# A change to a kernel

A Trainium2 kernel in raw Bass. Each change is traced through the code before it is run; then its result is given, and at the end why.

## The inputs

The reference program's inputs, by name, type and shape:

~~~text
x: float32 [4, 256, 128]
ctx_1024: float32 [4, 1601, 128]
L0_attn_Wq: float32 [128, 128]
L0_attn_bq: float32 [128]
L0_attn_Wk: float32 [128, 128]
L0_attn_bk: float32 [128]
L0_attn_Wv: float32 [128, 128]
L0_attn_bv: float32 [128]
L0_attn_rel_emb: float32 [16, 511]
L0_xattn_hW: float32 [128, 128]
L0_xattn_hb: float32 [128]
L0_xattn_cW: float32 [128, 128]
L0_xattn_cb: float32 [128]
L0_xattn_qW: float32 [128, 128]
L0_xattn_qb: float32 [128]
L0_xattn_kW: float32 [128, 128]
L0_xattn_kb: float32 [128]
L0_xattn_vW: float32 [128, 128]
L0_xattn_vb: float32 [128]
L0_xattn_oW: float32 [128, 128]
L0_xattn_ob: float32 [128]
L0_ffn_centroids: float32 [8, 128]
L0_ffn_ln_g: float32 [8, 128]
L0_ffn_ln_b: float32 [8, 128]
L0_ffn_W1: float32 [8, 128, 512]
L0_ffn_b1: float32 [8, 512]
L0_ffn_W2: float32 [8, 512, 128]
L0_ffn_b2: float32 [8, 128]
L1_attn_w_qkv: float32 [3072, 128]
L1_attn_w_out: float32 [128, 1024]
L1_attn_ln_w: float32 [128]
L1_attn_ln_b: float32 [128]
L1_xattn_Wq: float32 [128, 128]
L1_xattn_Wk: float32 [128, 128]
L1_xattn_Wv: float32 [128, 128]
L1_xattn_Wo: float32 [128, 128]
L1_ffn_Wqkv: float32 [6, 128, 3072]
L1_ffn_q_scale: float32 [6, 64]
L1_ffn_k_scale: float32 [6, 64]
L1_ffn_Wo: float32 [6, 1024, 128]
L1_ffn_ln_g: float32 [6, 128]
L1_ffn_ln_b: float32 [6, 128]
L1_ffn_W1: float32 [6, 128, 682]
L1_ffn_b1: float32 [6, 682]
L1_ffn_W2: float32 [6, 341, 128]
L1_ffn_b2: float32 [6, 128]
~~~

## The kernel

This version passes the check below. Parts that the changes do not touch are left out, as marked.

~~~python
from contextlib import ExitStack
import concourse.bass as bass
from concourse import mybir
F32 = mybir.dt.float32
BF16 = mybir.dt.bfloat16
ACT = mybir.ActivationFunctionType
ALU = mybir.AluOpType
AXX = mybir.AxisListType.X
P = 128
T = 1024
HC = 512
NB = 4
# ... lines 13 to 19 left out
XSCALE = 1.0 / float(P) ** 0.5
# ... lines 21 to 23 left out
CH = NH * DH // P
DEPTH, WIN = 6, 32
GI = 341
GT = 3
# ... lines 28 to 32 left out
L_G, L_B, L_B2, L_B1A, L_B1G = 0, 1, 2, 3, 6
NLV = 9
C_ID, C_MEAN, C_BLK, C_HM, C_PR, C_MD, C_MF, C_ROT = 0, 128, 256, 384, 400, 432, 560, 880
NCST = C_ROT + 4 * 2 * DH
def ln_steps(name, exact):
    return [f"{name}.{s}" for s in ["mean", "xc", "sq", "var", "rs"] + ["rc"] * exact + ["out"]]
def pairs(name, what):
    return [f"{name}.{w}{e}" for w in what for e in ("", "e")]
CHAIN = (ln_steps("A", True) + pairs("A", "qkv") + [f"A.{w}{j}" for j in range(2) for w in ("rc", "on", "ot", "res")]
         + ln_steps("B", True) + pairs("B", "hquws") + ["B.core"] + pairs("B", "cvo")
         + ln_steps("C", True) + ln_steps("C2", False) + ["C.addx"]
         + ["C.lg", "C.mx", "C.eq", "C.pr", "C.m2", "C.oh"] + [f"C.{w}{e}" for e in range(NE) for w in ("bc", "be")]
         + ["C.core"]
         + ln_steps("D", False) + ln_steps("D2", False) + ["D.addx", "D.aff"]
         + ln_steps("E", False) + pairs("E", "qw") + ["E.core"] + pairs("E", "vo")
         + ln_steps("F", False))
AT = {n: i for i, n in enumerate(CHAIN)}
LAYER = (["shift", "v", "core", "wo", "woe", "shift2"] + ln_steps("f", False) + ["aff", "ffn", "w2", "w2e"])
LAT = {n: i for i, n in enumerate(LAYER)}
def decoder(nc, xT, cst, vec, wa, rel, ctxT, ctxN, wb, cen, we1, we2, wd, we, lvec, wfq, scl, wfo, wf1, wf2, out):
    with ExitStack() as ctx:
        def sb(name, cols, dt=F32):
            return ctx.enter_context(nc.sbuf_tensor(name, [P, cols], dt))
        def sem(name):
            return ctx.enter_context(nc.semaphore(name))
        X, XC, SQ, RS, XN, XI = (sb(n, T) for n in ("X", "XC", "SQ", "RS", "XN", "XI"))
        CST = sb("CST", NCST)
        VEC = sb("VEC", NVEC)
        LV = sb("LV", NLV)
# ... lines 62 to 65 left out
        small = sb("small", 256)
# ... lines 67 to 70 left out
        MOE = sb("MOE", 2 * NE * FF)
        REL = sb("REL", AH * 3 * P)
# ... lines 73 to 124 left out
        OHT = small[:, 192:224].bitcast(BF16).rearrange("p (h a e) -> p h a e", h=2, e=NE)
# ... lines 126 to 157 left out
        HF3 = REL[:, CH * HC + 4 * P:CH * HC + 4 * P + GT * HC].rearrange("p (n t) -> p n t", n=GT)
# ... lines 159 to 165 left out
        GF3 = GF.rearrange("p (n t) -> p n t", n=GT)
# ... lines 167 to 170 left out
        WF1 = MOE[:, 6144:6144 + 2 * GI]
        WF2 = MOE[:, 6144 + 2 * GI:6144 + 2 * GI + GT * P].rearrange("p (j d) -> p j d", j=GT)
        LQ6 = MOE[:, 3072:3072 + DEPTH * 4 * DH]
        PS = [ctx.enter_context(nc.psum_tensor(f"ps{i}", [P, 512], F32)) for i in range(2)]
        PQ = ctx.enter_context(nc.psum_tensor("pq", [P, 4, 512], F32))
        PR = [ctx.enter_context(nc.psum_tensor(f"pr{i}", [P, 512], F32)) for i in range(2)]
        half = [sem("half0"), sem("half1")]
# ... lines 178 to 184 left out
        d_p, d_va, d_vd, d_s, d_mx, d_sub, d_e, d_t, d_pt, d_o, d_rc, d_on, d_wo, d_res, d_one = (
            sem(f"d_{n}") for n in "p va vd s mx sub e t pt o rc on wo res one".split())
        f_lv, f_tab, f_qp, f_sq, f_red, f_nrm, f_gd, f_rc1, f_t2, f_t1, f_add, f_km, f_v, f_va, f_cp, f_qt, f_ke = (
            sem(f"f_{n}") for n in "lv tab qp sq red nrm gd rc1 t2 t1 add km v va cp qt ke".split())
        f_s, f_mx, f_sub, f_e, f_t, f_pt, f_o, f_rc, f_on, f_g, f_a, f_ge, f_hh = (
            sem(f"f_{n}") for n in "s mx sub e t pt o rc on g a ge hh".split())
        ld_lv, ld_fq, ld_fo, ld_f1 = (sem(f"ld_{n}") for n in "lv fq fo f1".split())
# ... lines 192 to 209 left out
        def ln_pe(pe, name, src, halves=HALVES, turn=turn):
            for h in halves:
                turn(pe, h, f"{name}.mean")
                nc.tensor.matmul(PS[h][:, :], mean_w, at(src, h), start=True, stop=True).then_inc(half[h], 1)
            for h in halves:
                turn(pe, h, f"{name}.var")
                nc.tensor.matmul(PS[h][:, :], mean_w, SQ[:, cols(h)], start=True, stop=True).then_inc(half[h], 1)
        def ln_act(act, name, exact, halves=HALVES, turn=turn):
            for h in halves:
                turn(act, h, f"{name}.sq")
                nc.scalar.activation(SQ[:, cols(h)], XC[:, cols(h)], ACT.Square).then_inc(half[h], 1)
            for h in halves:
                turn(act, h, f"{name}.rs")
                nc.scalar.activation(RS[:, cols(h)], PS[h][:, :], ACT.Sqrt if exact else ACT.Abs_reciprocal_sqrt,
                                     bias=eps_ap).then_inc(half[h], 1)
        def ln_dve(dve, name, src, dst, exact, halves=HALVES, turn=turn):
            for h in halves:
                turn(dve, h, f"{name}.xc")
                nc.vector.tensor_tensor(XC[:, cols(h)], at(src, h), PS[h][:, :], ALU.subtract).then_inc(half[h], 1)
# ... lines 229 to 235 left out
        eps_ap = small[:, 255:256]
        def proj_pe(pe, name, w, src):
            for h in HALVES:
                turn(pe, h, name)
                nc.tensor.matmul(PS[h][:, :], w, src[:, cols(h)], start=True, stop=True).then_inc(half[h], 1)
        def bias_act(act, name, dst, col):
            for h in HALVES:
                turn(act, h, name)
                if col is None:
                    ins = nc.scalar.activation(dst[:, cols(h)], PS[h][:, :], ACT.Copy)
                else:
                    ins = nc.scalar.activation(dst[:, cols(h)], PS[h][:, :], ACT.Identity, bias=VEC[:, col:col + 1])
                ins.then_inc(half[h], 1)
        def add_dve(dve, name, dst, col, other):
            for h in HALVES:
                turn(dve, h, name)
                if col is None:
                    ins = nc.vector.tensor_tensor(dst[:, cols(h)], PS[h][:, :], other[:, cols(h)], ALU.add)
                else:
                    ins = nc.vector.scalar_tensor_tensor(dst[:, cols(h)], PS[h][:, :], VEC[:, col:col + 1],
                                                         other[:, cols(h)], ALU.add, ALU.add)
                ins.then_inc(half[h], 1)
        def x_pe(pe, k, W):
            name = ("B", "E")[k]
            def scores(t):
                b, h = t // 2, t // 4
                n = 8 * k + t
                if t % 4 == 0:
                    turn(pe, h, f"{name}.core")
# ... lines 265 to 271 left out
            def weigh(t):
                b, h, n = t // 2, t // 4, 8 * k + t
                pe.wait_ge(x_e, n + 1)
                def transposed(g):
# ... lines 276 to 280 left out
                    for j in range(4 * g, min(4 * g + 4, KT)):
                        rows = P if j < KT - 1 else KLAST
                        last = nc.tensor.transpose(PR[g % 2][0:rows, (j % 4) * P:(j % 4 + 1) * P],
                                                   PX3[:, t % 2, j * P:j * P + rows], ident)
                    last.then_inc(x_t, 1)
                def product(g):
# ... lines 287 to 292 left out
                    for j in range(4 * g, min(4 * g + 4, KT)):
                        rows = P if j < KT - 1 else KLAST
                        last = nc.tensor.matmul(PS[h][:, 0:P], PTX4[0:rows, t % 2, j, :], CN4[0:rows, b, j, :],
# ... lines 296 to 305 left out
            def turn_over(t):
                pe.wait_ge(x_on, 8 * k + t + 1)
                nc.tensor.transpose(PS[t // 4][:, P:2 * P], ONX3[:, t % 2, :], ident).then_inc(x_ot, 1)
# ... lines 309 to 317 left out
        def x_act(act, k):
            def take(u):
                act.wait_ge(x_ot, 8 * k + u + 1)
                nc.scalar.activation(XA[:, u * P:(u + 1) * P], PS[u // 4][:, P:2 * P], ACT.Copy).then_inc(x_at, 1)
            for t in range(9):
                if t >= 2:
                    take(t - 2)
                if t:
                    n = 8 * k + t - 1
                    for g in range(3):
# ... lines 328 to 330 left out
                        nc.scalar.activation(PTX4[:, (t - 1) % 2, 4 * g:4 * g + 4, :],
                                             PR[g % 2][:, :].rearrange("p (j q) -> p j q", q=P), ACT.Copy).then_inc(x_pta, 1)
                if t < 8:
# ... lines 334 to 337 left out
                    nc.scalar.activation(PX3[:, t % 2, :], PQ[:, :, :].rearrange("p a b -> p (a b)")[:, 0:SK], ACT.Exp,
                                         bias=small[:, 16 + t:17 + t], scale=XSCALE,
                                         accum_out=small[:, 24 + t:25 + t]).then_inc(x_e, 1)
            take(7)
        def x_dve(dve, k):
            for t in range(9):
                if t < 8:
                    n = 8 * k + t
                    dve.wait_ge(x_s, n + 1)
                    nc.vector.tensor_reduce(small[:, t:t + 1], PQ[:, :, :].rearrange("p a b -> p (a b)")[:, 0:SK],
                                            AXX, ALU.max, negate=True).then_inc(x_mx, 1)
                    dve.wait_ge(x_mx, n + 1)
                    nc.vector.tensor_tensor(small[:, 8 + t:9 + t], small[:, t:t + 1], small[:, 40 + t:41 + t],
                                            ALU.subtract).then_inc(x_nb1, 1)
                    dve.wait_ge(x_nb1, n + 1)
                    nc.vector.tensor_scalar(small[:, 16 + t:17 + t], small[:, 8 + t:9 + t], small[:, 40 + t:41 + t],
                                            XSCALE, ALU.add, ALU.mult).then_inc(x_nb2, 1)
                if t:
                    n, u = 8 * k + t - 1, t - 1
                    dve.wait_ge(x_t, 4 * n + 4)
                    if n >= 2:
                        dve.wait_ge(x_o, n - 1)
                    nc.vector.tensor_copy(PTX4[0:KLAST, u % 2, 12, :], PR[1][0:KLAST, 0:P]).then_inc(x_ptd, 1)
                    dve.wait_ge(x_e, n + 1)
                    nc.vector.reciprocal(small[:, 32 + u:33 + u], small[:, 24 + u:25 + u]).then_inc(x_rc, 1)
                    dve.wait_ge(x_rc, n + 1)
                    dve.wait_ge(x_o, n + 1)
                    if n >= 2:
                        dve.wait_ge(x_ot, n - 1)
                    nc.vector.tensor_scalar(ONX3[:, u % 2, :], PS[u // 4][:, 0:P], small[:, 32 + u:33 + u], None,
                                            ALU.mult).then_inc(x_on, 1)
        def PFS(n):
            return PF3[:, n, :].rearrange("p (q k) -> p q k", q=2)[:, :, 0:SEGF]
        F_BASE = len(CHAIN)
# ... lines 372 to 385 stand in the diff
            def tail_of(p, layer):
                def between(slot):
                    for name in TAIL[kind].get(slot, ()):
                        tail(name, p, layer)
                return between
            with eng.Fori(0, DEPTH - 1) as layer:
                core(0, layer)
                project(1, layer, tail_of(0, layer))
                core(1, layer)
                project(0, layer + 1, tail_of(1, layer))
            core(0, DEPTH - 1)
            project(1, DEPTH - 1, tail_of(0, DEPTH - 1))
            core(1, DEPTH - 1)
            for slot in range(SLOTS):
                tail_of(1, DEPTH - 1)(slot)
        @block.sync
        def _(sp):
            sp.dma_start(X[:, :], xT).then_inc(ld_x, 16)
            sp.dma_start(CST[:, :], cst).then_inc(ld_c, 16)
            sp.dma_start(W_A[:, :], wa).then_inc(ld_a, 16)
# ... lines 406 to 416 left out
            sp.wait_ge(half[1], AT["B.mean"])
            sp.dma_start(REL[:, 0:3 * NH * DH + CH * P], wd).then_inc(ld_d, 16)
            sp.dma_start(LV6[:, :].rearrange("p (l n) -> p l n", l=DEPTH), lvec.rearrange("l p n -> p l n")).then_inc(ld_lv, 16)
            for h in HALVES:
                sp.wait_ge(half[h], AT["C.core"] + 1)
# ... lines 422 to 424 left out
            sp.dma_start(WF1, wf1[0, :, :]).then_inc(ld_f1, 16)
            sp.dma_start(WF2, wf2[0, :, :].rearrange("p (j d) -> p j d", j=GT)).then_inc(ld_f1, 16)
            with sp.Fori(0, DEPTH - 1) as layer:
                fturn(sp, 1, layer, "core")
                sp.dma_start(WFQ, wfq[layer + 1, :, :]).then_inc(ld_fq, 16)
                fturn(sp, 1, layer, "woe")
                sp.dma_start(WFO, wfo[layer + 1, :, :].rearrange("p (c d) -> p c d", c=CH)).then_inc(ld_fo, 16)
                fturn(sp, 1, layer, "w2e")
                sp.dma_start(WF1, wf1[layer + 1, :, :]).then_inc(ld_f1, 16)
# ... lines 434 to 439 left out
        def _(pool):
# ... lines 441 to 449 left out
            def f_project(p, layer, between):
                base = layer * 32 + 16 * p
                def normalise(n):
                    k = KN3[:, n, :].rearrange("p (h k) -> p h k", k=DH)
                    if n % 2 == 0:
                        pool.wait_ge(f_rc1, layer * 4 + (2 * p + n // 2 + 1))
                        pool.wait_ge(f_add, base + (8 * (n // 2) + 6))
                    nc.gpsimd.tensor_tensor(k, k, NRC[:, 0, n, :].unsqueeze(2).to_broadcast([P, NH, DH]), ALU.mult).then_inc(f_km, 1)
                for v in range(SLOTS):
                    n, w, c, i = slot_of(v)
                    if w < 2:
                        t2 = T2F3[:, i % 2, :]
                        if (w, c) == ON_POOL:
                            m = layer * 8 + (4 * p + n + 1)
                            pool.wait_ge(f_cp, m)
                            pool.wait_ge(f_tab, layer + 1)
                            nc.gpsimd.tensor_tensor(t2.rearrange("p (h k) -> p h k", k=DH), t2.rearrange("p (h k) -> p h k", k=DH),
                                                    TABF[:, 1, n % 2, :].unsqueeze(1).to_broadcast([P, 8, DH]), ALU.mult).then_inc(f_t2, 1)
                            pool.wait_ge(f_t2, m)
                        dst = (KN3, QN3)[w][:, n, c * 512:(c + 1) * 512]
# ... lines 470 to 476 stand in the diff
        @block.tensor
        def _(pe):
            pe.wait_ge(ld_x, 16)
            pe.wait_ge(ld_c, 16)
            ln_pe(pe, "A", X)
            pe.wait_ge(ld_a, 16)
            proj_pe(pe, "A.q", W_A[:, 0:P], XN)
            proj_pe(pe, "A.k", W_A[:, P:2 * P], XN)
            for h in HALVES:
                turn(pe, h, "A.v")
                for t in range(4):
                    last = nc.tensor.matmul(PS[h][:, t * P:(t + 1) * P], XN[:, h * HC + t * P:h * HC + (t + 1) * P],
                                            W_A[:, 2 * P:3 * P], start=True, stop=True)
                last.then_inc(half[h], 1)
            def a_scores(u):
                b, hp, q = u // 16, u // 2 % 8, u % 2
                if u % 16 == 0:
                    pe.wait_ge(half[b // 2], AT["A.ve"] + 1)
                    pe.wait_ge(a_km, b + 1)
# ... lines 496 to 499 left out
            def a_transpose(u):
# ... lines 501 to 503 left out
                for i in range(2):
                    for k in range(2):
                        last = nc.tensor.transpose(PR[u % 2][:, (2 * i + k) * P:(2 * i + k + 1) * P],
# ... lines 507 to 520 left out
            def a_out(b):
                turn(pe, b // 2, f"A.ot{b % 2}")
                for q in range(2):
                    last = nc.tensor.transpose(PS[b // 2][:, q * P:(q + 1) * P], ON_A[:, b % 2, q, :], ident)
# ... lines 525 to 542 left out
            for h in HALVES:
                turn(pe, h, "B.s")
                for t in range(4):
                    c = h * HC + t * P
                    nc.tensor.matmul(PS[h][:, t:t + 1], XQ[:, c:c + P], VEC[:, V_KB:V_KB + 1], start=True, stop=False)
                    last = nc.tensor.matmul(PS[h][:, t:t + 1], XU[:, c:c + P], VEC[:, V_CB:V_CB + 1], start=False, stop=True)
# ... lines 549 to 558 left out
            for h in HALVES:
                turn(pe, h, "C.lg")
                for t in range(4):
                    last = nc.tensor.matmul(PS[h][:, t * NE:(t + 1) * NE], XN[:, h * HC + t * P:h * HC + (t + 1) * P],
                                            CEN[:, :], start=True, stop=True)
                last.then_inc(half[h], 1)
            for e in range(NE):
                for h in HALVES:
                    turn(pe, h, f"C.bc{e}")
                    for t in range(4):
                        last = nc.tensor.matmul(PS[h][:, t * P:(t + 1) * P], OHT[:, h, t, e:e + 1].to_broadcast([P, P]),
                                                IDB[:, :], start=True, stop=True)
                    last.then_inc(half[h], 1)
            def w2(u):
# ... lines 573 to 576 left out
                for j in range(FT):
                    last = nc.tensor.matmul(PR[u % 2][:, :], W2M[:, e, j, :], HM4[:, u % 2, j, :], start=(j == 0), stop=(j == FT - 1))
                last.then_inc(c_y, 1)
            for u in range(2 * NE):
# ... lines 581 to 586 left out
                if u:
                    w2(u - 1)
            w2(2 * NE - 1)
# ... lines 590 to 592 left out
            def d_project(g):
                if g == 0:
                    for h in HALVES:
                        turn(pe, h, "E.mean")
# ... lines 597 to 614 left out
            for u in range(32 + 5):
# ... lines 616 to 630 left out
                if 0 <= u - 1 < 32:
# ... lines 632 to 636 left out
                    for i in range(4):
                        last = nc.tensor.transpose(PR[job % 2][:, i * P:(i + 1) * P], PD4[:, v % 2, i, :], ident)
                    last.then_inc(d_t, 1)
                if 0 <= u - 2 < 32:
# ... lines 641 to 644 left out
                    for i in range(4):
                        last = nc.tensor.matmul(PS[v % 2][:, i * (DH + 1):(i + 1) * (DH + 1)], PTD4[:, v % 2, i, :],
                                                VD4[:, v // 4 % 4, 2 * (4 * (v % 4 // 2) + i) + v % 2, :], start=True, stop=True)
                    last.then_inc(d_o, 1)
                if 6 <= u < 36 and u % 4 >= 2:
# ... lines 650 to 653 left out
                    for i in range(4):
                        c = 4 * g + i
                        last = nc.tensor.transpose(PR[job % 2][:, i * P:(i + 1) * P], OD3[:, n % 2, c * P:(c + 1) * P], ident)
# ... lines 657 to 660 left out
                    if n >= 2:
                        pe.wait_ge(d_res, n - 1)
                    for h in (d_va, d_vd):
                        pe.wait_ge(h, 6 * (min(u, 31) // 8 + 1))
                    for c in range(CH):
                        last = nc.tensor.matmul(PQ[:, 2 + n % 2, 0:P], WDO[:, c, :], OTD3[:, c, :], start=(c == 0), stop=(c == CH - 1))
                    last.then_inc(d_wo, 1)
            pe.wait_ge(d_res, 8)
            ln_pe(pe, "E", X)
            pe.wait_ge(ld_e, 16)
            proj_pe(pe, "E.q", W_E[:, 0:P], XN)
            proj_pe(pe, "E.w", W_E[:, P:2 * P], XQ)
            x_pe(pe, 1, XW)
            proj_pe(pe, "E.v", W_E[:, 2 * P:3 * P], XA)
            proj_pe(pe, "E.o", W_E[:, 3 * P:4 * P], XI)
            ln_pe(pe, "F", X)
            def f_project(p, layer, between):
                fturn(pe, p, layer, "v")
                pe.wait_ge(ld_fq, layer * 16 + 32)
# ... lines 680 to 692 stand in the diff
                    between(v)
            def f_core(p, layer):
                base = layer * 64 + 32 * p
                jbase = layer * 96 + 48 * p
                kbase = layer * 32 + 16 * p
                pe.wait_ge(f_va, layer * 16 + (8 * p + 8))
# ... lines 699 to 708 stand in the diff
                    last.then_inc(f_qt, 1)
                transpose_qk(0)
                for u in range(32 + 4):
                    if u < 32:
                        k = u // 2
                        if u % 2 == 0 and k + 1 < 16:
                            transpose_qk(k + 1)
                        pe.wait_ge(f_ke, kbase + (k + 1))
                        if u >= 2:
                            pe.wait_ge(f_sub, base + (u - 1))
                        nc.tensor.matmul(PQ[:, u % 2, 0:2 * SEGF], IDB[:, :], MFB[:, :], start=True, stop=False)
                        for q in range(2):
                            last = nc.tensor.matmul(PQ[:, u % 2, q * SEGF:(q + 1) * SEGF], QTF3[:, k % 2, q * P:(q + 1) * P],
                                                    KPF4[:, k % 2, u % 2, q * P:q * P + SEGF], start=False, stop=(q == 1))
                        last.then_inc(f_s, 1)
                    if 0 <= u - 2 < 32:
                        v = u - 2
                        job = f_job["p", v]
                        pe.wait_ge(f_e, base + (v + 1))
                        if job >= 2:
                            pe.wait_ge(f_pt, jbase + (job - 1))
                        for i in range(3):
                            last = nc.tensor.transpose(PR[job % 2][:, i * P:(i + 1) * P],
# ... lines 732 to 745 left out
                    if u >= 5 and u % 2 == 1:
                        k = (u - 4) // 2
                        job = f_job["o", k]
                        pe.wait_ge(f_on, kbase + (k + 1))
                        pe.wait_ge(f_pt, jbase + (job - 1))
                        for q in range(2):
                            last = nc.tensor.transpose(PR[job % 2][:, q * P:(q + 1) * P], ONF[:, k % 2, q, :], ident)
                        last.then_inc(f_t, 1)
            def f_tail(name, p, layer):
                xs = XSF[:, cols(p)]
                if name == "wo":
                    fturn(pe, p, layer, "wo")
                    pe.wait_ge(f_pt, layer * 96 + (48 * p + 48))
                    pe.wait_ge(ld_fo, layer * 16 + 16)
                    for c in range(CH):
                        last = nc.tensor.matmul(PS[p][:, :], WFO[:, c, :], OTF[:, c, :], start=(c == 0), stop=(c == CH - 1))
                    last.then_inc(half[p], 1)
                elif name in ("f.mean", "f.var"):
                    fturn(pe, p, layer, name)
                    src = xs if name == "f.mean" else SQ[:, cols(p)]
                    nc.tensor.matmul(PS[p][:, :], mean_w, src, start=True, stop=True).then_inc(half[p], 1)
# ... lines 767 to 779 stand in the diff
                        m = min(P, GI - i * P)
                        last = nc.tensor.matmul(PS[p][:, :], WF2[0:m, i, :], HF3[0:m, i, :], start=(i == 0), stop=(i == GT - 1))
                    last.then_inc(half[p], 1)
            local_layers(pe, "pe", f_project, f_core, f_tail)
        @block.scalar
        def _(act):
            act.wait_ge(cast, 2)
            ln_act(act, "A", True)
            act.wait_ge(ld_v, 16)
            bias_act(act, "A.ke", KA, V_BK)
            bias_act(act, "A.ve", VA, None)
            for u in range(64):
                q = u % 2
                act.wait_ge(a_ns, u + 1)
                if u >= 2:
                    act.wait_ge(a_t, u - 1)
                for i in range(2):
                    h = 2 * (u // 2 % 8) + i
                    c = 64 + (u // 16 % 2) * 32 + q * AH + h
                    last = nc.scalar.activation(PA4[:, u % 2, i, :], NS4[:, u % 2, i, :], ACT.Exp, scale=-1.0,
                                                bias=small[:, 240 + 2 * (u % 4) + i:241 + 2 * (u % 4) + i],
                                                accum_out=small[:, c:c + 1])
# ... lines 802 to 811 left out
            for e in range(NE):
                for h in HALVES:
                    turn(act, h, f"C.be{e}")
                    nc.scalar.activation(OH[:, e, cols(h)], PS[h][:, :], ACT.Copy).then_inc(half[h], 1)
            for u in range(2 * NE):
                for j in range(FT):
# ... lines 818 to 821 left out
                    nc.scalar.activation(HM4[:, u % 2, j, :], PQ[:, j, :], ACT.Relu, bias=VEC[:, k:k + 1]).then_inc(c_r, 1)
# ... lines 823 to 835 left out
            for u in range(32 + 4):
                if u < 32 and u % 8 == 0:
                    d_evac(u // 8)
                if 0 <= u - 1 < 32:
# ... lines 840 to 844 left out
                    nc.scalar.activation(PTD4[:, v % 2, :, :], PR[job % 2][:, :].rearrange("p (i q) -> p i q", i=4),
# ... lines 846 to 849 left out
                if u >= 6 and u % 4 >= 2:
# ... lines 851 to 855 left out
                    nc.scalar.activation(OTD3[:, 4 * g:4 * g + 4, :], PR[job % 2][:, :].rearrange("p (i q) -> p i q", i=4),
# ... lines 857 to 863 left out
            def f_project(p, layer, between):
                base = layer * 32 + 16 * p
                def norms(j):
                    act.wait_ge(f_red, base + 8 * (j + 1))
                    nc.scalar.activation(NRM[:, :, 2 * j:2 * j + 2, :], NSQ[:, :, 2 * j:2 * j + 2, :], ACT.Sqrt).then_inc(f_nrm, 1)
                for v in range(SLOTS):
                    n, w, c, i = slot_of(v)
                    if w == 2:
                        act.wait_ge(f_v, layer * 16 + (8 * p + i + 1))
                        nc.scalar.activation(VF4[:, n, 8 * c:8 * c + 8, 0:DH], PQ[:, v % 4, :].rearrange("p (h k) -> p h k", k=DH),
                                             ACT.Copy).then_inc(f_va, 1)
                    else:
                        act.wait_ge(f_qp, base + (i + 1))
                        if i >= 2:
                            act.wait_ge(f_red, base + (i - 1))
                        nc.scalar.activation(SQF3[:, i % 2, :], PQ[:, v % 4, :], ACT.Square).then_inc(f_sq, 1)
                        if (w, c) == ON_POOL:
                            act.wait_ge(f_add, base + (i - 1))
                            nc.scalar.activation(T2F3[:, i % 2, :].rearrange("p (h s k) -> p h s k", s=2, k=DH // 2),
                                                 PQ[:, v % 4, :].rearrange("p (h s k) -> p h s k", s=2, k=DH // 2)[:, :, ::-1, :],
# ... lines 884 to 891 stand in the diff
                kbase = layer * 32 + 16 * p
                def take_qk(k):
                    act.wait_ge(f_qt, kbase + (k + 1))
                    if k >= 2:
                        act.wait_ge(f_s, base + (2 * k - 2))
                    nc.scalar.activation(QTF3[:, k % 2, :], PS[p][:, 0:SEQ], ACT.Copy)
                    for r in range(2):
                        rows = slice(64 * r, 64 * r + 64)
                        last = nc.scalar.activation(KPF4[rows, k % 2, r, WIN:WIN + SEQ], PS[p][rows, SEQ:2 * SEQ], ACT.Copy)
                    last.then_inc(f_ke, 1)
                take_qk(0)
                for u in range(32 + 4):
                    if u < 32 and u % 2 == 0 and u // 2 + 1 < 16:
                        take_qk(u // 2 + 1)
                    if 0 <= u - 2 < 32:
                        v = u - 2
                        job = f_job["p", v]
                        act.wait_ge(f_t, jbase + (job + 1))
                        if v >= 2:
                            act.wait_ge(f_o, base + (v - 1))
                        nc.scalar.activation(PTF4[:, v % 2, :, :], PR[job % 2][:, 0:3 * P].rearrange("p (i q) -> p i q", i=3),
                                             ACT.Copy).then_inc(f_pt, 1)
                    if u < 32:
                        act.wait_ge(f_sub, base + (u + 1))
                        nc.scalar.activation(PFS(u % 3), PFS(u % 3), ACT.Exp, scale=QK_SCALE).then_inc(f_e, 1)
                    if u >= 5 and u % 2 == 1:
                        k = (u - 4) // 2
                        job = f_job["o", k]
                        act.wait_ge(f_t, jbase + (job + 1))
                        nc.scalar.activation(OTF[:, k % 8, (k // 8) * SEQ:(k // 8 + 1) * SEQ], PR[job % 2][:, 0:SEQ],
                                             ACT.Copy).then_inc(f_pt, 1)
            def f_tail(name, p, layer):
                if name == "f.sq":
                    fturn(act, p, layer, name)
                    nc.scalar.activation(SQ[:, cols(p)], XC[:, cols(p)], ACT.Square).then_inc(half[p], 1)
                elif name == "f.rs":
                    fturn(act, p, layer, name)
                    nc.scalar.activation(RS[:, cols(p)], PS[p][:, :], ACT.Abs_reciprocal_sqrt, bias=eps_ap).then_inc(half[p], 1)
                elif name.startswith("ffn"):
# ... lines 931 to 937 stand in the diff
            dve.wait_ge(ld_c, 16)
            nc.vector.tensor_copy(IDB[:, :], ident).then_inc(cast, 1)
            nc.vector.memset(small[:, 224:256], EPS).then_inc(cast, 1)
            nc.vector.memset(small[:, 0:192], 0.0).then_inc(cast, 1)
            nc.vector.tensor_copy(MDB[:, :], CST[:, C_MD:C_MD + P]).then_inc(cast, 1)
            nc.vector.tensor_copy(MFB[:, :], CST[:, C_MF:C_MF + 2 * SEGF]).then_inc(cast, 1)
            dve.wait_ge(cast, 3)
            ln_dve(dve, "A", X, XN, True)
            dve.wait_ge(ld_v, 16)
            for h in HALVES:
                turn(dve, h, "A.qe")
                nc.vector.tensor_scalar(QA[:, cols(h)], PS[h][:, :], VEC[:, V_BQ:V_BQ + 1], ADK ** -0.5,
                                        ALU.add, ALU.mult).then_inc(half[h], 1)
            dve.wait_ge(ld_rel, 16)
            def a_out(b):
                h, j = b // 2, b % 2
                r = small[:, 128 + 32 * j:160 + 32 * j]
                turn(dve, h, f"A.rc{j}")
                dve.wait_ge(a_e, 16 * (b + 1))
                nc.vector.reciprocal(r, small[:, 64 + 32 * j:96 + 32 * j]).then_inc(half[h], 1)
# ... lines 958 to 962 left out
            def a_residual(b):
# ... lines 964 to 966 left out
                nc.vector.scalar_tensor_tensor(x, PS[h][:, 0:SEQ], VEC[:, V_BV:V_BV + 1], x, ALU.add, ALU.add).then_inc(half[h], 1)
            for u in range(64 + 2):
                if u < 64:
# ... lines 970 to 973 left out
                    for i in range(2):
                        h = 2 * (u // 2 % 8) + i
                        last = nc.vector.tensor_tensor_reduce(
                            out=NS4[:, u % 2, i, :], in0=PQ[:, u % 2, i * SEQ:(i + 1) * SEQ],
                            in1=rel3[:, h, P - q * P:P - q * P + SEQ], scale=-1.0, scalar=BIG,
                            op0=ALU.add, op1=ALU.min, accum_out=small[:, 240 + 2 * (u % 4) + i:241 + 2 * (u % 4) + i])
                    last.then_inc(a_ns, 1)
                if u >= 1 and u - 1 < 64:
# ... lines 982 to 985 left out
                    nc.vector.tensor_copy(PTA4[:, v % 2, :, :], PR[v % 2][:, :].rearrange("p (j q) -> p j q", j=4)).then_inc(a_pt, 1)
# ... lines 987 to 993 left out
            for h in HALVES:
                turn(dve, h, "B.se")
                nc.vector.tensor_copy(small[:, 40 + 4 * h:44 + 4 * h], PS[h][:, 0:4]).then_inc(half[h], 1)
            x_dve(dve, 0)
            for h in HALVES:
                turn(dve, h, "B.core")
                dve.wait_ge(x_at, 4 * (h + 1))
                nc.vector.memset(small[:, 48 + h:49 + h], 0.0).then_inc(half[h], 1)
# ... lines 1002 to 1008 left out
            for h in HALVES:
                lg = small[:, 64 + 32 * h:96 + 32 * h].rearrange("p (a e) -> p a e", e=NE)
                mx = small[:, 128 + 8 * h:132 + 8 * h]
                m2 = small[:, 132 + 8 * h:136 + 8 * h]
                ps = PS[h][:, 0:32].rearrange("p (a e) -> p a e", e=NE)
# ... lines 1014 to 1023 left out
            def expert_in(u):
                e, h = u // 2, u % 2
                if u < 2:
                    dve.wait_ge(half[h], AT["C.core"])
# ... lines 1028 to 1033 left out
            for u in range(2 * NE):
# ... lines 1035 to 1040 left out
                nc.vector.scalar_tensor_tensor(YE3[:, u % 2, :], PR[u % 2][:, :], VEC[:, V_EB2 + e:V_EB2 + e + 1],
# ... lines 1042 to 1044 left out
            for h in HALVES:
                dve.wait_ge(c_acc, 2 * NE)
                turn(dve, h, "C.core")
                nc.vector.memset(small[:, 48 + h:49 + h], 0.0).then_inc(half[h], 1)
# ... lines 1049 to 1053 left out
            for h in HALVES:
                turn(dve, h, "D.aff")
# ... lines 1056 to 1068 left out
            for u in range(32 + 5):
                if u < 32:
                    if u % 8 == 0:
                        d_evac(u // 8)
                    mx = small[:, 64 + 4 * (u % 2):68 + 4 * (u % 2)]
# ... lines 1074 to 1081 left out
                if 0 <= u - 2 < 32:
                    v = u - 2
                    n = v // 4
                    rc = small[:, 72 + 4 * (v % 2):76 + 4 * (v % 2)]
                    o4 = PS[v % 2][:, 0:4 * (DH + 1)].rearrange("p (i k) -> p i k", i=4)
# ... lines 1087 to 1100 left out
            nc.vector.memset(small[:, 40:48], 0.0).then_inc(cast, 1)
            dve.wait_ge(cast, 6)
            x_dve(dve, 1)
            for h in HALVES:
                turn(dve, h, "E.core")
                dve.wait_ge(x_at, 8 + 4 * (h + 1))
                nc.vector.memset(small[:, 48 + h:49 + h], 0.0).then_inc(half[h], 1)
# ... lines 1108 to 1115 left out
            def shift(p):
                y, xs = (z[:, cols(p)].rearrange("p (j t) -> p j t", j=2) for z in (YF, XSF))
                nc.vector.tensor_copy(xs[0:64], y[0:64])
                nc.vector.memset(xs[64:128, :, 0:1], 0.0)
                return nc.vector.tensor_copy(xs[64:128, :, 1:SEQ], y[64:128, :, 0:SEQ - 1])
            def f_project(p, layer, between):
                base = layer * 32 + 16 * p
                fturn(dve, p, layer, "shift")
                shift(p).then_inc(half[p], 1)
                if p == 0:
                    dve.wait_ge(f_add, base)
# ... lines 1127 to 1130 left out
                def inverse(j):
                    m = layer * 4 + (2 * p + j + 1)
                    nrm = NRM[:, :, 2 * j:2 * j + 2, :]
                    dve.wait_ge(f_nrm, m)
                    nc.vector.tensor_scalar(nrm, nrm, 1e-12, None, ALU.max).then_inc(f_gd, 1)
                    dve.wait_ge(f_gd, m)
                    nc.vector.reciprocal(NRC[:, :, 2 * j:2 * j + 2, :], nrm).then_inc(f_rc1, 1)
                for v in range(SLOTS):
                    n, w, c, i = slot_of(v)
                    if w < 2:
                        raw = PQ[:, v % 4, :]
                        t1 = (KN3, QN3)[w][:, n, c * 512:(c + 1) * 512].rearrange("p (h k) -> p h k", k=DH)
                        dve.wait_ge(f_sq, base + (i + 1))
                        nc.vector.tensor_reduce(NSQ[:, w, n, 8 * c:8 * c + 8], SQF3[:, i % 2, :].rearrange("p (h k) -> p h k", k=DH),
                                                AXX, ALU.add).then_inc(f_red, 1)
                        if (w, c) == ON_POOL:
                            dve.wait_ge(f_cp, layer * 8 + (4 * p + n + 1))
                        else:
                            if i >= 2:
                                dve.wait_ge(f_add, base + (i - 1))
                            nc.vector.tensor_tensor(T2F3[:, i % 2, :].rearrange("p (h s k) -> p h s k", s=2, k=DH // 2),
                                                    raw.rearrange("p (h s k) -> p h s k", s=2, k=DH // 2)[:, :, ::-1, :],
                                                    TABF[:, 2 * (1 - w) + 1, n % 2, :].rearrange("p (s k) -> p s k", s=2).unsqueeze(1)
                                                    .to_broadcast([P, 8, 2, DH // 2]), ALU.mult)
                        nc.vector.tensor_tensor(t1, raw.rearrange("p (h k) -> p h k", k=DH),
                                                TABF[:, 2 * (1 - w), n % 2, :].unsqueeze(1).to_broadcast([P, 8, DH]),
# ... lines 1157 to 1172 stand in the diff
                        dve.wait_ge(f_s, base + (u + 1))
                        nc.vector.tensor_reduce(mx, s2, AXX, ALU.max).then_inc(f_mx, 1)
                        dve.wait_ge(f_mx, base + (u + 1))
                        if u >= 3:
                            dve.wait_ge(f_t, jbase + (f_job["p", u - 3] + 1))
                        for q in range(2):
                            last = nc.vector.tensor_scalar(PFS(u % 3)[:, q, :], s2[:, q, :], mx[:, q:q + 1],
                                                           NRC[:, 1, 2 * (u // 16) + q, u % 16:u % 16 + 1], ALU.subtract, ALU.mult)
                        last.then_inc(f_sub, 1)
                    if u >= 4 and u % 2 == 0 and u - 3 < 32:
                        k = (u - 3) // 2
                        rc = small[:, 72 + 4 * (k % 2):76 + 4 * (k % 2)]
                        o4 = PQ[:, 2 + k % 2, 0:4 * (DH + 1)].rearrange("p (i k) -> p i k", i=4)
                        dve.wait_ge(f_o, base + (2 * k + 2))
                        nc.vector.reciprocal(rc.unsqueeze(2), o4[:, :, DH:DH + 1]).then_inc(f_rc, 1)
                        dve.wait_ge(f_rc, kbase + (k + 1))
                        if k >= 2:
                            dve.wait_ge(f_t, jbase + (f_job["o", k - 2] + 1))
                        nc.vector.tensor_tensor(ONF[:, k % 2, :, :].rearrange("p q (i k) -> p (q i) k", k=DH), o4[:, :, 0:DH],
                                                rc.unsqueeze(2).to_broadcast([P, 4, DH]), ALU.mult).then_inc(f_on, 1)
                fturn(dve, p, layer, "core")
                nc.vector.memset(small[:, 48:49], 0.0).then_inc(half[p], 1)
            def f_tail(name, p, layer):
                xs, y, xc = XSF[:, cols(p)], YF[:, cols(p)], XC[:, cols(p)]
                if name in ("woe", "shift2", "f.xc", "f.out", "aff", "w2e"):
                    fturn(dve, p, layer, name)
                if name == "woe":
                    nc.vector.tensor_tensor(y, y, PS[p][:, :], ALU.add).then_inc(half[p], 1)
                    if p == 0:
                        nc.vector.tensor_copy(LV[:, :], LV6[:, bass.ds(layer * NLV, NLV)]).then_inc(f_lv, 1)
                elif name == "shift2":
                    shift(p).then_inc(half[p], 1)
                elif name == "f.xc":
                    nc.vector.tensor_tensor(xc, xs, PS[p][:, :], ALU.subtract).then_inc(half[p], 1)
                elif name == "f.out":
                    nc.vector.tensor_tensor(xs, xc, RS[:, cols(p)], ALU.mult).then_inc(half[p], 1)
                elif name == "aff":
                    dve.wait_ge(f_lv, layer + 4)
                    nc.vector.tensor_scalar(xs, xs, LV[:, L_G:L_G + 1], LV[:, L_B:L_B + 1], ALU.mult, ALU.add).then_inc(half[p], 1)
                elif name.startswith("ffn"):
                    i = int(name[3])
# ... lines 1214 to 1220 stand in the diff
                        dve.wait_ge(f_hh, layer * 6 + (3 * p + 3))
                        nc.vector.memset(small[:, 48:49], 0.0).then_inc(half[p], 1)
                elif name == "w2e":
                    nc.vector.scalar_tensor_tensor(y, PS[p][:, :], LV[:, L_B2:L_B2 + 1], y, ALU.add, ALU.add).then_inc(half[p], 1)
            local_layers(dve, "dve", f_project, f_core, f_tail)
            for h in HALVES:
                dve.wait_ge(half[h], F_END)
                nc.vector.tensor_tensor(X[:, cols(h)], X[:, cols(h)], YF[:, cols(h)], ALU.add).then_inc(half[h], 1)
def kernel(**inputs):
    import numpy as np
    import concourse.bacc as _bacc
    from concourse import mybir as _mybir
    from concourse.bass_utils import run_bass_kernel_spmd as _run
    i = {k: np.asarray(v) for k, v in inputs.items()}
    f = np.float32
    def cols(*vs):
        return np.stack(vs, axis=1)
    cst = np.zeros((P, NCST), f)
    cst[:, C_ID:C_ID + P] = np.eye(P)
# ... lines 1240 to 1280 left out
    b1[:, :, :GI] = i['L1_ffn_b1'].reshape(DEPTH, 2, GI)
    lvec[:, :, L_B1A:L_B1A + 2 * GT] = b1.reshape(DEPTH, 2 * GT, P).transpose(0, 2, 1)
# ... lines 1283 to 1285 left out
    w2 = np.zeros((DEPTH, GT * P, P), f)
    w2[:, :GI] = i['L1_ffn_W2']
    arrays = {
# ... lines 1289 to 1303 left out
        "wf2": w2.reshape(DEPTH, GT, P, P).transpose(0, 2, 1, 3).reshape(DEPTH, P, GT * P),
# ... lines 1305 to 1315 left out
~~~

## The check

Each version is built for the chip and then run in the instruction-level simulator with its race detector on. The run must end, and the outputs must be finite and agree with the reference within bounds. A version can fail by a data race, a semaphore race, a deadlock, NaN or inf, wrong values, a read of memory that it has not written, or a refusal by the build. The simulator fills memory that was never written with NaN and refuses most reads of bytes that still belong to an earlier tile.

## Change 1, to the kernel above

~~~diff
--- before.py
+++ after.py
@@ -372,14 +372,18 @@
         F_END = F_BASE + DEPTH * len(LAYER)
         def fturn(eng, p, layer, name):
             eng.wait_ge(half[p], layer * len(LAYER) + (F_BASE + LAT[name]))
-        SLOTS = 24
+        KINDS = [(0, 0), (0, 0), (0, 1), (0, 1), (0, 2), (0, 2), (1, 0), (1, 0), (1, 1), (1, 1), (1, 2), (1, 2),
+                 (2, 0), (2, 0), (2, 1), (2, 1), (3, 0), (3, 0), (3, 1), (3, 1), (2, 2), (2, 2), (3, 2), (3, 2)]
+        SLOTS = len(KINDS)
         ON_POOL = (1, 1)
-        TAIL = {"pe": {3: ("wo",), 7: ("f.mean",), 9: ("f.var",), 12: ("ffn0",), 14: ("ffn1",), 16: ("ffn2",), 19: ("w2",)},
-                "act": {6: ("f.sq",), 8: ("f.rs",), 11: ("ffn0",), 13: ("ffn1",), 15: ("ffn2",)},
-                "dve": {3: ("woe", "shift2"), 6: ("f.xc",), 8: ("f.out", "aff"), 12: ("ffn0",), 13: ("ffn1",), 15: ("ffn2",), 19: ("w2e",)},
+        TAIL = {"pe": {3: ("wo",), 7: ("f.mean",), 9: ("f.var",), 12: ("ffn0",), 13: ("ffn1",), 15: ("ffn2",), 19: ("w2",)},
+                "act": {6: ("f.sq",), 8: ("f.rs",), 12: ("ffn0",), 14: ("ffn1",), 15: ("ffn2",)},
+                "dve": {3: ("woe", "shift2"), 6: ("f.xc",), 8: ("f.out", "aff"), 12: ("ffn0",), 14: ("ffn1",), 16: ("ffn2",), 19: ("w2e",)},
                 "pool": {}}
+        def ffn_banks(p, i):
+            return ((PR[0], PR[1]), (PS[1 - p], PR[0]), (PR[1], PS[1 - p]))[i]
         def slot_of(v):
-            n, w, c = v // 6, v % 6 // 2, v % 2
+            (n, w), c = KINDS[v], v % 2
             return n, w, c, 2 * n + c if w == 2 else 4 * n + 2 * w + c
         def local_layers(eng, kind, project, core, tail):
             project(0, 0, lambda slot: None)
@@ -470,7 +474,7 @@
                         pool.wait_ge(f_t1, base + (i + 1))
                         nc.gpsimd.tensor_tensor(dst, dst, t2, ALU.add).then_inc(f_add, 1)
                     if v in (14, 16):
-                        normalise((v - 14) // 2)
+                        normalise(int(v == 16))
                 normalise(2)
                 normalise(3)
             local_layers(pool, "pool", f_project, lambda p, layer: None, lambda name, p, layer: None)
@@ -680,13 +684,13 @@
                 for v in range(SLOTS):
                     n, w, c, i = slot_of(v)
                     if v >= 4:
-                        _, w4, c4, i4 = slot_of(v - 4)
+                        n4, w4, c4, i4 = slot_of(v - 4)
                         if w4 == 2:
                             pe.wait_ge(f_va, layer * 16 + (8 * p + i4 + 1))
                         else:
                             pe.wait_ge(f_t1, layer * 32 + (16 * p + i4 + 1))
                             if (w4, c4) == ON_POOL:
-                                pe.wait_ge(f_cp, layer * 8 + (4 * p + (v - 4) // 6 + 1))
+                                pe.wait_ge(f_cp, layer * 8 + (4 * p + n4 + 1))
                     w0 = (1, 0, 2)[w] * NH * DH + c * 512
                     nc.tensor.matmul(PQ[:, v % 4, :], XSF[:, p * HC + n * P:p * HC + (n + 1) * P], WFQ[:, w0:w0 + 512],
                                      start=True, stop=True).then_inc(f_v if w == 2 else f_qp, 1)
@@ -699,10 +703,9 @@
                 def transpose_qk(k):
                     j, c = k // 8, k % 8
                     pe.wait_ge(f_km, layer * 8 + (4 * p + 2 * j + 2))
-                    if k == 0:
-                        pe.wait_ge(f_add, layer * 32 + (16 * p + 16))
-                        pe.wait_ge(half[p], layer * len(LAYER) + (F_BASE + LAT["core"]))
-                    else:
+                    if c == 0:
+                        pe.wait_ge(f_add, layer * 32 + (16 * p + 8 * j + 8))
+                    if k:
                         pe.wait_ge(f_ke, kbase + k)
                     for i, src in enumerate((QN3, QN3, KN3, KN3)):
                         last = nc.tensor.transpose(PS[p][:, i * P:(i + 1) * P], src[:, 2 * j + i % 2, c * P:(c + 1) * P], ident)
@@ -767,13 +770,16 @@
                 elif name.startswith("ffn"):
                     i = int(name[3])
                     m = min(P, GI - i * P)
+                    gate, value = ffn_banks(p, i)
                     if i == 0:
                         fturn(pe, p, layer, "ffn")
                         pe.wait_ge(ld_f1, layer * 32 + 32)
-                    else:
-                        pe.wait_ge(f_hh, layer * 6 + (3 * p + i))
-                    nc.tensor.matmul(PR[0][0:m, :], WF1[:, GI + i * P:GI + i * P + m], xs, start=True, stop=True).then_inc(f_g, 1)
-                    nc.tensor.matmul(PR[1][0:m, :], WF1[:, i * P:i * P + m], xs, start=True, stop=True).then_inc(f_a, 1)
+                    if i == 2:
+                        pe.wait_ge(f_hh, layer * 6 + (3 * p + 1))
+                    nc.tensor.matmul(gate[0:m, :], WF1[:, GI + i * P:GI + i * P + m], xs, start=True, stop=True).then_inc(f_g, 1)
+                    if i:
+                        pe.wait_ge(f_ge, layer * 6 + (3 * p + i))
+                    nc.tensor.matmul(value[0:m, :], WF1[:, i * P:i * P + m], xs, start=True, stop=True).then_inc(f_a, 1)
                 elif name == "w2":
                     fturn(pe, p, layer, "w2")
                     for i in range(GT):
@@ -884,8 +890,9 @@
                                                  ACT.Copy).then_inc(f_cp, 1)
                     if v == 9:
                         norms(0)
+                    if v == 20:
+                        norms(1)
                     between(v)
-                norms(1)
             def f_core(p, layer):
                 base = layer * 64 + 32 * p
                 jbase = layer * 96 + 48 * p
@@ -931,7 +938,7 @@
                     i = int(name[3])
                     m = min(P, GI - i * P)
                     act.wait_ge(f_g, layer * 6 + (3 * p + i + 1))
-                    nc.scalar.activation(GF3[0:m, i, :], PR[0][0:m, :], ACT.Gelu, bias=LV[0:m, L_B1G + i:L_B1G + i + 1]).then_inc(f_ge, 1)
+                    nc.scalar.activation(GF3[0:m, i, :], ffn_banks(p, i)[0][0:m, :], ACT.Gelu, bias=LV[0:m, L_B1G + i:L_B1G + i + 1]).then_inc(f_ge, 1)
             local_layers(act, "act", f_project, f_core, f_tail)
         @block.vector
         def _(dve):
@@ -1157,16 +1164,19 @@
                                                 ALU.mult).then_inc(f_t1, 1)
                     if v == 12:
                         inverse(0)
+                    if v == 22:
+                        inverse(1)
                     between(v)
-                inverse(1)
-                fturn(dve, p, layer, "v")
-                dve.wait_ge(f_rc1, layer * 4 + (2 * p + 2))
-                nc.vector.memset(small[:, 48:49], 0.0).then_inc(half[p], 1)
             def f_core(p, layer):
                 base = layer * 64 + 32 * p
                 jbase = layer * 96 + 48 * p
                 kbase = layer * 32 + 16 * p
                 for u in range(32 + 4):
+                    if u == 1:
+                        fturn(dve, p, layer, "v")
+                        dve.wait_ge(f_rc1, layer * 4 + (2 * p + 2))
+                        dve.wait_ge(f_va, layer * 16 + (8 * p + 8))
+                        nc.vector.memset(small[:, 48:49], 0.0).then_inc(half[p], 1)
                     if u < 32:
                         mx = small[:, 64 + 2 * (u % 2):66 + 2 * (u % 2)]
                         s2 = PQ[:, u % 2, 0:2 * SEGF].rearrange("p (q k) -> p q k", q=2)
@@ -1214,7 +1224,7 @@
                     m = min(P, GI - i * P)
                     dve.wait_ge(f_ge, layer * 6 + (3 * p + i + 1))
                     dve.wait_ge(f_a, layer * 6 + (3 * p + i + 1))
-                    nc.vector.scalar_tensor_tensor(HF3[0:m, i, :], PR[1][0:m, :], LV[0:m, L_B1A + i:L_B1A + i + 1], GF3[0:m, i, :],
+                    nc.vector.scalar_tensor_tensor(HF3[0:m, i, :], ffn_banks(p, i)[1][0:m, :], LV[0:m, L_B1A + i:L_B1A + i + 1], GF3[0:m, i, :],
                                                    ALU.add, ALU.mult).then_inc(f_hh, 1)
                     if i == GT - 1:
                         fturn(dve, p, layer, "ffn")
~~~

### Trace

1. The hunks, in order.
- `KINDS`/`slot_of`: new order of (n, w) over 24 slots. It governs PQ bank `v % 4` and the counter indices i.
- `TAIL`: new slots for ffn steps on PE, ACT and DVE.
- `ffn_banks`: the gate/value pairs become (PR0,PR1), (PS[1-p],PR0), (PR1,PS[1-p]).
- Pool: `normalise(int(v == 16))`.
- PE project: `n4` in the f_cp wait.
- PE `transpose_qk`: f_add waits split by j, the half[p] wait removed, the f_ke wait kept for k>0.
- PE ffn: the f_hh wait only at i=2 (value 1), an f_ge wait before the value matmul for i>0.
- ACT: `norms(1)` moved to v=20; Gelu reads the new bank.
- DVE: `inverse(1)` at v=22. The "v" increment moves to u=1 of the core and gains an f_va wait.
- DVE ffn: the value bank is taken from the function.

2. Are the counters still monotone?
For w<2, i=4n+2w+c. v0..3 give 0..3, v6..9 give 4..7, v12..15 give 8..11, v16..19 give 12..15.
For w=2, i=2n+c. v4,5 give 0,1; v10,11 give 2,3; v20,21 give 4,5; v22,23 give 6,7.
Both run upward without gaps, so f_qp, f_sq, f_red, f_t1, f_add, f_v and f_va keep their meaning. ON_POOL falls at v=3, 9, 15, 19 with n=0..3, so f_cp reaches n+1 in order and `n4 + 1` is the right wait. The old `(v - 4) // 6` would have been wrong at v-4=19, where it gives 3 by luck, and at 15, where it gives 2.

3. PQ reuse.
PE at v=16 overwrites bank 0, held by v=12 (i4=8), after f_t1 >= 9. At v=19 it needs v=15: f_t1 12 and f_cp 3. At v=23 it needs v=19: f_t1 16 and f_cp 4.
The last four slots are all w=2, so every bank ends with an ACT evacuation. Core begins with `pe.wait_ge(f_va, layer * 16 + (8 * p + 8))`, which covers the score writes to banks 0 and 1.

4. Norms and normalise.
`norms(1)` at ACT v=20 waits f_red base+16, and i=15 is reduced at DVE v=19. `inverse(1)` at DVE v=22 waits f_nrm, raised by ACT after v=20.
`normalise(0)` after pool v=14 needs f_add base+6. The K parts of n=0,1 are i=0,1,4,5, all below 6. `normalise(2)` needs base+14, and K of n=2,3 is i=8,9,12,13. Both hold. The argument `int(v == 16)` gives 0 and 1, exactly as before.

5. Can PE transpose too early, now that f_add 16 is not awaited at k=0?
For j=0 the sources are QN3/KN3 n=0,1, i=0..7. The waits are f_add base+8 and f_km 4p+2 (normalise 0 and 1). At k=8, c==0 again: f_add 16 and f_km 4p+4. Pool meanwhile writes only n=2,3, which are different bytes.

6. What did the removed half[p] wait protect?
Transpose k=0 writes PS[p]. Its last users are w2/w2e of the older tail p and now the FFN of tail 1-p, which borrows PS[p]. The former precede shift(p), awaited by PE's `fturn(pe, p, layer, "v")`. The latter precede PE's w2 at slot 19, whose fturn follows DVE's `f_hh` 3(1-p)+3. That f_hh implies the f_ge steps as well.

7. DVE at u=0 reads NRC[:,1,0:2,0] before the explicit f_rc1 wait. Is that ordered on the same engine?
The Trainium skill's VectorE page says the DRAIN does not make a same-engine read after write safe, so this needs a chain. f_s base+1 follows PE's f_km wait, and that follows pool's `pool.wait_ge(f_rc1, ...2p+1)`. inverse(0) is therefore complete. u=16 reads n=2,3, after the u=1 wait for 2p+2.

8. SP reloads WFQ when half[1] reaches "core".
That increment now follows f_va 8p+8, which requires f_v of v=23, the last projection matmul. The TensorE page states that matmuls complete in program order, so all WFQ reads are done. The half count per layer is unchanged: one increment for "v", then fturn "core" at the end.

9. FFN banks, p=0 (tail inside project(1)).
ffn0: PR0 gate, PR1 value. Core reads of PR ended by wo's f_pt wait.
ffn1: the gate goes to PS[1]. Its last reader is w2e(1) or the F norm, before shift(1), which project(1) awaited. The value goes to PR0 after f_ge>=1, so Gelu 0 has left PR0.
ffn2: the gate goes to PR1 after f_hh>=1, so DVE has left PR1. The value goes to PS[1] after f_ge>=2, so Gelu 1 has left PS[1].
For p=1 the offset 3p gives 4 and 5, and the bank is PS[0].
The last tail runs after core(1,5). PS[0] was read by w2e(0,5), earlier in DVE order than the f_sub that core waited on. Each matmul is one whole bank with start=True. Row counts are 128, 128, 85 on both sides.

10. Deadlock around slots 12 to 19.
PE@13 waits f_ge 1, ACT@12, which waits f_g 1 from PE@12. PE@15 waits f_hh 1 (DVE@12) and f_ge 2 (ACT@14).
ACT v14 needs PE v14 and f_red base+9 (DVE v13). DVE v13 needs ACT v13 and f_add base+8 (pool v9). None needs PE past 15.
ACT@15 waits f_g 3 from PE@15. DVE@14 waits f_ge 2 and f_a 2. DVE@16 waits f_ge 3 and f_a 3, and its v16 waits PE v16, which needs only v12's f_t1.
DVE v15 (ON_POOL) needs f_cp from ACT v15, which wants f_add base+10, pool v13; no cycle.
PE w2@19 follows DVE@16; PE v17..19 need DVE v13..15. DVE w2e@19 waits w2. ACT@20 needs DVE v19's f_red, raised before w2e. Slots below 12 are unchanged. No cycle appears.

11. LV, GF, HF.
Gelu i writes GF3[i] and DVE writes HF3[i], separate slices, so dropping f_hh at i=1 costs nothing there. LV is recopied only in woe of p=0, after the previous tail's f_ge waits on DVE.

12. Does an earlier core start hit an aliased buffer?
Pool may still add with T2F3 for i=14,15 while ACT writes QTF3/KPF4 and DVE writes PFS(0). The lines defining those views are left out, so an overlap cannot be judged.
T2F3 reuse in the next project is safe: the k=8 transpose waited f_add 16, and DVE's f_s waits follow it.

13. Weighing.
No printed line gives a fault. The riskiest new access is the FFN's loan of PS[1-p], closed by the f_ge and shift waits and, towards the next core, by w2's turn. The hidden buffer views are the remaining risk. The forecast is that the version passes.

Verdict before the run: it passes the check (chance of passing: 80 in 100).

### Result

The version passed the check.

## Why change 1 passed

A near version failed with a data race:

~~~text
RaceCondition: Single-core race (core 0)
WRITE(MOE) without proper synchronization with prior op READ(MOE) which is PE instruction #2436, but this WRITE is only synchronized with PE instructions through #2434. The current op is SDMA packets on HWDGE queue of SP (qSPDynamicHW) engines 0,1,2,3,4,5,6,7,8,9,10,11,12,13,14,15 (#26 on engine 0).
Prior Instruction I-4411 :  PE Matmult wait:S[f_t1]>=R[PE_tmp_4408] out=[dt.float32@pq_set+1024:[[2048, 128], [1, 512]]] in=[dt.float32@MOE_set+2048:[[8192, 128], [1, 512]], dt.float32@WORK_set+14912:[[24660, 128], [1, 128]]] start_tensor_calc=True stop_tensor_calc=True tile_size=(128, 128) tile_position=(0, 0)  update:S[f_v]++1
[cut]
~~~

From that version to this one:

~~~diff
--- before.py
+++ after.py
@@ -1168,7 +1168,4 @@
                         inverse(1)
                     between(v)
-                fturn(dve, p, layer, "v")
-                dve.wait_ge(f_rc1, layer * 4 + (2 * p + 2))
-                nc.vector.memset(small[:, 48:49], 0.0).then_inc(half[p], 1)
             def f_core(p, layer):
                 base = layer * 64 + 32 * p
@@ -1176,4 +1173,9 @@
                 kbase = layer * 32 + 16 * p
                 for u in range(32 + 4):
+                    if u == 1:
+                        fturn(dve, p, layer, "v")
+                        dve.wait_ge(f_rc1, layer * 4 + (2 * p + 2))
+                        dve.wait_ge(f_va, layer * 16 + (8 * p + 8))
+                        nc.vector.memset(small[:, 48:49], 0.0).then_inc(half[p], 1)
                     if u < 32:
                         mx = small[:, 64 + 2 * (u % 2):66 + 2 * (u % 2)]
~~~

The easiest place to break was SP's reload of WFQ for the next layer. SP waits only on `fturn(sp, 1, layer, "core")`, so the DVE "v" increment must mean that every projection matmul has read WFQ.

The near version raised that increment after `inverse(1)`, guarded only by `f_rc1`. With `norms(1)` now at ACT slot 20, this chain covers PE only through slot 20. Slots 21, 22 and 23 come later and also read WFQ (w = 2). The message shows this: the read is in `pq_set+1024`, which is PQ bank 2, waits on `f_t1` and updates `f_v`, which fits slot 22. It is PE #2436, while the sync reaches #2434, likely slot 20. That the SP write is the WFQ reload is likely, as only MOE is named.

In the passing kernel before the change, `norms(1)` stood after ACT's whole slot loop, so `f_rc1` implied all eight V evacuations.

This version adds `dve.wait_ge(f_va, layer * 16 + (8 * p + 8))` before the increment. ACT raises that count only after `f_v` of slot 23, and the TensorE page says matmuls complete in program order. The increment sits at u = 1, after DVE's first core pass. That pass waits for `f_s` base+1, which PE raises only after its own wait for `f_va` 8p+8 at the start of the core, so the new place alone already covers slot 23. The two runs do not separate the move from the added wait. PE's first transpose no longer waits for it, so there is no cycle. The rule applied is the message's: the write must be synchronized with the earlier read.

The trace in hindsight. The forecast was right. Step 8 decided it: it tied the SP reload to `f_va` 8p+8 and slot 23, the cover that the near version's early increment lacks.

Step 2 is false in "would have been wrong at v-4=19" and "at 15": 19 // 6 = 3 and 15 // 6 = 2 are the right n, as are 0 at slot 3 and 1 at slot 9, so `n4` changes no number. Step 10 is false in "f_red base+9 (DVE v13)": that count is i = 8, reduced at DVE slot 12. It is also false in "Slots below 12 are unchanged": ACT's `ffn0` left slot 11 for 12.

Step 12 rested on left-out views; the pass settles that doubt for the simulator only. A chip run is not run.

To carry over. When slots are reordered or a norm step moves earlier, recheck every semaphore that stood for "all reads of this buffer are done", above all before a DMA that reloads the buffer, and count which matmul the wait chain really reaches.
